# A change to a kernel

A Trainium2 kernel in raw Bass. Each change is traced through the code before it is run; then its result is given, and at the end why.

## The inputs

From the reference program:

~~~python
kernel_name = 'mk_gnn_preln_d2_gnn_r16_192b42'
~~~

The reference program's inputs, by name, type and shape:

~~~text
x: float32 [3125, 256]
src: int32 [100000]
dst: int32 [100000]
edge_attr_64: float32 [100000, 64]
edge_type_16: int32 [100000]
L0_gnn_W1: float32 [320, 256]
L0_gnn_b1: float32 [256]
L0_gnn_W2: float32 [256, 256]
L0_gnn_b2: float32 [256]
L0_gnn_Wg: float32 [320, 256]
L0_gnn_bg: float32 [256]
L0_gnn_gamma: float32 [256]
L0_gnn_beta: float32 [256]
L1_gnn_Wf: float32 [16, 256, 256]
L1_gnn_Wb: float32 [16, 256, 256]
L1_gnn_loop_weight: float32 [256, 256]
L1_gnn_forward_bias: float32 [256]
L1_gnn_backward_bias: float32 [256]
L1_gnn_self_bias: float32 [256]
~~~

## The kernel

This version passes the check below. Parts that the changes do not touch are left out, as marked.

~~~python
import concourse.bass as bass
from concourse import mybir
from contextlib import ExitStack
F32 = mybir.dt.float32
F32R = mybir.dt.float32r
I32 = mybir.dt.int32
ALU = mybir.AluOpType
ACT = mybir.ActivationFunctionType
AX = mybir.AxisListType
RMAX = bass.bass_isa.ReduceOp.max
P = 128
NODES, H, DE, RELS = 3125, 256, 64, 16
# ... lines 13 to 16 left out
J = 4
SE = J * P
ST = -(-EDGES // SE)
COLS = ST * J
HK = H // P
AW = H + 2
# ... lines 23 to 26 left out
GB = 5
# ... lines 28 to 36 left out
RR = COLS // RG
RP = ST // RG
GS = 4
# ... lines 40 to 50 stand in the diff
    proj = [nc.dram_tensor(f"proj{d}", (RELS * NPAD, H), F32, kind="Internal").ap() for d in range(2)]
    sorted1 = nc.dram_tensor("sorted1", (P, COLS), F32, kind="Internal").ap()
    sorted2 = nc.dram_tensor("sorted2", (P, COLS), F32, kind="Internal").ap()
    ctx = ExitStack()
    with ctx:
        def sb(name, shape, dt=F32):
            return ctx.enter_context(nc.sbuf_tensor(name, shape, dt))
# ... lines 58 to 61 left out
        res = sb("res", [P, NB, H])
        acc = sb("acc", [P, NB, AW])
        stats = sb("stats", [P, NB, 6])
        mv = sb("mv", [P, NB, 2])
        rstd = sb("rstd", [P, NB])
        nmr = sb("nmr", [P, NB])
        inv = sb("inv", [P, NB])
        eps_t = sb("eps_t", [P, 1])
        ones_c = sb("ones_c", [P, 1])
        ws = sb("ws", [P, 2, 2, 2 * H], F32R)
        w2s = ws[:, 0, :, :].rearrange("p c (k f) -> p c k f", k=HK)
        wbs = ws[:, 1, :, :]
        bias_k = sb("bias_k", [P, 2, H], F32R)
        ones_k = sb("ones_k", [P, P], F32R)
# ... lines 76 to 83 stand in the diff
        dst_f = sb("dst_f", [P, COLS])
        src_f = sb("src_f", [P, COLS])
        row_src = sb("row_src", [P, COLS], I32)
        src_t = sb("src_t", [P, COLS], I32)
        key = sb("key", [P, COLS])
        srt = sb("srt", [P, COLS])
        row_dst = sb("row_dst", [P, COLS], I32)
        tops = sb("tops", [P, 8 * S2])
        win = [sb(f"win{k}", [1, ST], I32) for k in range(2)]
        slot = sb("slot", [P, GS, J], I32)
        gslot = sb("gslot", [P, 2 * RF, J], I32)
        gslot2 = sb("gslot2", [P, RS, J], I32)
        onehot = sb("onehot", [P, 3, J, P])
        fa = sb("fa", [P, 10240])
        pbuf = fa[:, 0:4096].rearrange("p (a j f) -> p a j f", a=2, j=J)
        gate = fa[:, 4096:6144].rearrange("p (a j f) -> p a j f", a=2, j=J)
        ea = fa[:, 8192:8192 + SE].rearrange("p (a e) -> p a e", a=2)
# ... lines 101 to 104 left out
        w2raw = fa[:, 7232:7744]
        wtop = fa[:, 9216:10240].rearrange("p (k f) -> p k f", k=HK)
        bias_raw = fa[0:2, 6144:6144 + 2 * H].rearrange("p (d f) -> p d f", d=2)
# ... lines 108 to 115 stand in the diff
        wraw = fa[:, 8192:10240].rearrange("p (a k r f) -> p a k r f", a=2, k=HK, r=2)
        wred = fa[:, 6800:6800 + 2 * ST].rearrange("p (a s) -> p a s", a=2)
        ohf = onehot[:, :, :, :].rearrange("p a j n -> p a (j n)")
        wex = [t.rearrange("p (a s) -> p a s", a=2) for t in (ohf[0:1, 1, 0:2 * ST], fa[0:1, 7624:7624 + 2 * ST])]
        wall = [t.rearrange("p (a s) -> p a s", a=2) for t in (ohf[:, 2, 0:2 * ST], fa[:, 7232:7232 + 2 * ST])]
        hr = sb("hr", [P, 16896], F32R)
# ... lines 122 to 124 left out
        msg_all = hr[:, 5120:5120 + 4 * J * AW].rearrange("p (a c j f) -> p a c j f", a=2, c=2, j=J)
        msg_counts = hr[:, 5120:5120 + 4 * J * AW].bitcast(F32).rearrange("p (a c j f) -> p a c j f", a=2, c=2, j=J)[:, :, 0, :, H:AW]
        msg = msg_all[:, :, :, :, 0:H]
        onehot0 = hr[:, 9248:9248 + 3 * SE].rearrange("p (a j n) -> p a j n", a=3, j=J)
        hT = hr[:, 0:12800].rearrange("p (c k n) -> p c k n", c=2, k=HK)
        wsp = hr[:, 12800:16896].rearrange("p (a c k f) -> p a c k f", a=2, c=2, k=HK)
# ... lines 131 to 133 left out
        raw2 = hr[:, 0:RS * J * AW].bitcast(F32).rearrange("p (a j f) -> p a j f", a=RS, j=J)
        onehot2 = [fa[:, c:c + 2 * SE].rearrange("p (j n) -> p j n", j=J) for c in (8192, 9216, 4224, 5248, 2064, 3096)]
        further_onehot = fa[:, 6272:6272 + SE].rearrange("p (j n) -> p j n", j=J)
        PARTS = ((1, 0), (0, 1), (0, 0))
        pu = pb("pu", [P, HK, SE])
# ... lines 139 to 146 stand in the diff
        s_memset = sem("s_memset")
        s_x = [sem(f"s_xin{k}") for k in range(2)]
        s_wt = sem("s_wt")
# ... lines 150 to 188 left out
        s_gath = [[sem(f"s_gath{k}_{h}") for h in range((2, RF, RS)[k])] for k in range(3)]
# ... lines 190 to 199 left out
        s_mlo = sem("s_mlo")
        s_oh = [sem(f"s_oh{k}") for k in range(3)]
        s_agg = [sem(f"s_agg{k}") for k in range(3)]
        s_add = [sem(f"s_add{k}") for k in range(3)]
        s_xoh = [sem(f"s_xoh{k}") for k in range(3)]
        s_xadd = [sem(f"s_xadd{k}") for k in range(3)]
        s_ones = sem("s_ones")
        s_rows2 = sem("s_rows2")
        s_xagg = [sem(f"s_xagg{k}") for k in range(3)]
        s_self = sem("s_self")
        s_sb = sem("s_sb")
# ... lines 211 to 214 left out
        s_pev = [sem(f"s_pev{k}") for k in range(5)]
# ... lines 216 to 221 left out
        def past(s, n):
            return not isinstance(s, int) or s >= n
        def group(g):
            return range(GB * g, GB * (g + 1))
        def turned(k, b):
            bank = (pa[:, 0, 0:H], pa[:, 1, 0:H], pc[:, 2, :])[b % (3 if k else 2)]
            return bank.rearrange("p (k n) -> p k n", k=HK)
        def evacuate(eng, copy, q, b):
            n = b % 5
            eng.wait_ge(s_proj, NB * q + b + 1)
            if b >= 5:
# ... lines 233 to 239 stand in the diff
            with eng.Fori(0, ST // 2 - 1) as i:
                yield 2 * i + 2, 0, i + 1
                yield 2 * i + 3, 1, i + 1
        def windows_of(eng, k, s, n):
            _, words = nc.values_load_multi_w_load_instructions(
                win[k][0:1, bass.ds(s, n)], engines=(eng.engine,), min_val=0, max_val=(1 << 24) - 1,
                skip_runtime_bounds_check_because="the program packs them")
            return [(bounded(eng, w & 31), bounded(eng, (w >> 5) & 31), (w >> 10) & 0x3FFF) for w in words]
        def bounded(eng, v):
            return eng.snap(nc.s_assert_within(v, 0, NB - 1, skip_runtime_bounds_check_because="they are blocks' numbers"))
        def quads(eng):
            for n in range(GS):
                yield n, n, 0
            with eng.Fori(1, ST // GS) as i:
                for n in range(GS):
                    yield GS * i + n, n, i
        def sixteens(eng):
            def sixteen(i):
                for m in range(2 * RF):
                    yield 2 * RF * i + GS + m, (GS + m) % RF, 2 * i + (GS + m) // RF, (GS + m) % (2 * RF)
# ... lines 260 to 262 left out
            with eng.Fori(1, (ST - GS) // (2 * RF) - 1) as i:
                yield from sixteen(i)
            yield from sixteen((ST - GS) // (2 * RF) - 1)
        def twelves(eng):
            def twelve(i):
                for m in range(RS):
                    yield RS * i + GS + m, (GS + m) % RS, i + (GS + m) // RS
# ... lines 270 to 276 left out
        def _(sp):
# ... lines 278 to 288 left out
            for s, par, pair in supertiles(sp):
                if past(s, 2):
                    sp.wait_ge(s_eal, s - 1)
                sp.dma_start(ea[:, par, :], ea_t[bass.ds(s, 1), :, :].rearrange("o d e -> (o d) e")).then_inc(s_ea[par], 16)
            wv = Wrel.rearrange("(q r) (k p) f -> q p k r f", r=2, p=P)
            pv = [proj[d].rearrange("(q r b p) f -> q p b r f", r=2, b=NB, p=P) for d in range(2)]
            def load_weights(q, par):
                for kk in range(HK):
                    sp.dma_start(wraw[:, par, kk, :, :],
                                 wv[bass.ds(q, 1), :, kk, :, :].rearrange("q p r f -> (q p) r f")).then_inc(s_wrel[par], 16)
            def store_projections(q, d):
                for b in range(NB):
                    n = b % 5
                    sp.wait_ge(s_pev[n], 5 * q + b // 5 + 1)
                    sp.dma_start(pv[d][bass.ds(q - d * (NQ // 2), 1), :, b, :, :].rearrange("q p r f -> (q p) r f"),
                                 pstage[n]).then_inc(s_pst[n], 16)
# ... lines 305 to 314 left out
            sp.wait_ge(s_add[0], ST)
# ... lines 316 to 324 left out
            with sp.Fori(NQ // 4, NQ // 4 + 2) as i:
# ... lines 326 to 333 left out
            with sp.Fori(NQ // 4 + 2, NQ // 2 - 1) as i:
# ... lines 335 to 345 left out
        def _(pool):
            nc.gpsimd.iota(slot_iota, pattern=[[1, P]], base=0, channel_multiplier=0)
            nc.gpsimd.iota(slot_base, pattern=[[P, NB]], base=0, channel_multiplier=0)
            nc.gpsimd.memset(ident[:, :], 0.0).then_inc(s_pool, 1)
            pool.wait_ge(s_pool, 1)
            nc.gpsimd.affine_select(out=ident[:, :], in_=ident[:, :], compare_op=ALU.not_equal, fill=1.0,
                                    base=0, pattern=[[-1, P]], channel_multiplier=1).then_inc(s_memset, 1)
            def reduce_windows(k):
                pool.wait_ge(s_wmm[k], 1)
                nc.gpsimd.partition_all_reduce(wall[k].rearrange("p a s -> p (a s)"),
                                               wred.rearrange("p a s -> p (a s)"), P, RMAX).then_inc(s_wall[k], 1)
            for k in range(3):
                for c, more in ((s_xoh[k], 0), (s_xagg[k], 0), (s_xadd[k], 1)):
                    pool.sem_inc(c, NB + more)
            reduce_windows(0)
            for k in range(TS):
                pool.wait_ge(s_tabst[k], 16 * -(-(NB - k) // TS))
            pool.wait_ge(s_idx, 48)
            nc.gpsimd.tensor_copy(slot[:, 0:2, :].rearrange("p a j -> p (a j)"), src_t[:, 0:2 * J]).then_inc(s_plan, 1)
            pool.wait_ge(s_ready, 1)
            def gather_nodes(s, n):
                if past(s, 2):
                    pool.wait_ge(s_u, s - 1)
                    pool.wait_ge(s_gsum, s - 1)
                pool.wait_ge(s_plan, s if past(s, 2) else 1)
                pool.sem_inc(s_go, 1)
                for j in range(J):
                    if j == J // 2 and past(s, 3):
                        pool.wait_ge(s_msg, s - 2)
                        pool.sem_inc(s_go, 1)
                    pool.indirect_dma_start(pbuf[:, n % 2, j, :], None, ptab[:, :],
                                            bass.IndirectOffsetOnAxis(ap=slot[:, n, j:j + 1], axis=0)
                                            ).then_inc(s_gath[0][n % 2], 16)
                    if not isinstance(s, int) or s + 2 < ST:
                        of = s + 2 if isinstance(s, int) else pool.snap(nc.s_assert_within(s + 2, 0, ST - 1, skip_runtime_bounds_check_because="the last are left out"))
                        last = nc.gpsimd.tensor_copy(slot[:, (n + 2) % GS, j:j + 1], src_t[:, bass.ds(J * of + j, 1)])
# ... lines 382 to 385 left out
            with pool.Fori(1, ST // GS - 1) as i:
# ... lines 387 to 391 left out
            def copy_index(slots, at, j, rows, s, done):
                s = s if isinstance(s, int) else pool.snap(nc.s_assert_within(s, 0, ST - 1, skip_runtime_bounds_check_because="the last are left out"))
                last = nc.gpsimd.tensor_copy(slots[:, at, j:j + 1], rows[:, bass.ds(J * s + j, 1)])
                if j == J - 1:
                    last.then_inc(done, 1)
            def ends(s, ahead):
                return isinstance(s, int) and s + ahead >= ST
# ... lines 399 to 405 stand in the diff
                    pool.wait_ge(s_rows, s - RF + 2)
                else:
                    pool.wait_ge(s_rows, 1)
                    if s == RF - 1:
                        pool.wait_ge(s_self, NB)
                pool.sem_inc(s_go, 1)
                for j in range(J):
                    pool.indirect_dma_start(gbuf[n][:, j, :], None, proj[0][:, :],
                                            bass.IndirectOffsetOnAxis(ap=gslot[:, at, j:j + 1], axis=0)
                                            ).then_inc(s_gath[1][n], 16)
                    if not ends(s, RF):
                        copy_index(gslot, (at + RF) % (2 * RF), j, row_src, s + RF, s_rows)
            reduce_windows(1)
            nc.gpsimd.tensor_copy(gslot2[:, 0:RS - GS, :].rearrange("p a j -> p (a j)"), row_dst[:, 0:(RS - GS) * J]).then_inc(s_rows2, 1)
            for n in range(5):
                pool.wait_ge(s_pst[n], 16 * 5 * NQ)
            for s, n, rnd in twelves(pool):
                if past(s, RS):
                    pool.wait_ge(s_agg[2], s - RS + 2)
                pool.wait_ge(s_rows2, s - RS + GS + 2 if past(s, RS - GS) else 1)
                pool.sem_inc(s_go, 1)
                for j in range(J):
                    pool.indirect_dma_start(raw2[:, n, j, 0:H], None, proj[1][:, :],
                                            bass.IndirectOffsetOnAxis(ap=gslot2[:, n, j:j + 1], axis=0)
                                            ).then_inc(s_gath[2][n], 16)
                    if not ends(s, RS - GS):
                        if j == 0 and past(s, GS):
                            pool.wait_ge(s_gath[2][(n - GS) % RS], 16 * J * (rnd + 1 if n >= GS else rnd))
                        copy_index(gslot2, (n - GS) % RS, j, row_dst, s + RS - GS, s_rows2)
        @block.scalar
        def _(act):
# ... lines 437 to 439 left out
            def normalise(k, b, src, func):
                if k == 0 and b in (0, XA):
                    act.wait_ge(s_norm[k], 1 + b // XA)
                elif k == 2 and b % GB == 0:
                    act.wait_ge(s_norm[k], b // GB + 1)
# ... lines 445 to 459 left out
            def table_high(b):
# ... lines 461 to 463 left out
                nc.scalar.copy(hTt[:, b % 2, 0, :, :], pa[:, b % 2, 0:H].rearrange("p (k n) -> p k n", k=HK)).then_inc(s_thi, 1)
            act.wait_ge(s_wt, 64)
            nc.scalar.copy(wtops[:, 0, :, :], wtop).then_inc(s_wthi, 1)
# ... lines 467 to 475 left out
            def features_high(s, par, pair):
# ... lines 477 to 480 left out
                nc.scalar.copy(eas[:, par, 0, :], ea[:, par, :]).then_inc(s_eah, 1)
# ... lines 482 to 491 left out
            def messages_high(s, par):
                act.wait_ge(s_msg, s + 1)
                if past(s, 2):
                    act.wait_ge(s_add[0], s - 1)
                nc.scalar.copy(msg[:, par, 0, :, :], gate[:, par, :, :]).then_inc(s_mhi, 1)
# ... lines 497 to 507 left out
            with act.Fori(1, ST // GS - 1) as r:
# ... lines 509 to 511 left out
            def transposed_high(b):
                act.wait_ge(s_tr[1], b + 1)
                nc.scalar.copy(hT[:, 0, :, b * P:(b + 1) * P], turned(1, b)).then_inc(s_hhi, 1)
            def relations(i, next_i):
                for u in range(2):
                    if next_i is True or u == 0:
                        weights_high(2 * i + u + 1, 1 - u, i + u)
                    for b in range(NB):
                        evacuate(act, nc.scalar.copy, 2 * i + u, b)
            def weights_high(q, par, half):
                act.wait_ge(s_wrel[par], 16 * HK * (half + 1))
                if past(q, 2):
                    act.wait_ge(s_proj, NB * (q - 1))
                nc.scalar.copy(wsp[:, par, 0, :, :].rearrange("p k f -> p (k f)"),
                               wraw[:, par, :, :, :].rearrange("p k r f -> p (k r f)")).then_inc(s_whi, 1)
            def node_group(g):
                if g < NB // GB:
                    sqrt_var(1, g, GB * g, GB * (g + 1))
                if g == 0:
                    weights_high(0, 0, 0)
                for n in range(GB + 1):
                    if 1 <= g <= NB // GB and n < GB:
                        normalise(2, group(g - 1)[n], res, ACT.Relu)
                    if g >= 2 and n >= 1:
                        evacuate(act, nc.scalar.copy, 0, group(g - 2)[n - 1])
                    if 1 <= g <= NB // GB and n >= 1:
                        transposed_high(group(g - 1)[n - 1])
                if g < NB // GB:
                    sqrt_var(2, g, GB * g, GB * (g + 1))
                elif g == NB // GB:
                    weights_high(1, 1, 0)
            for g in range(NB // GB + 2):
                node_group(g)
            weights_high(2, 0, 1)
            for b in range(NB):
                evacuate(act, nc.scalar.copy, 1, b)
            with act.Fori(1, NQ // 4) as i:
                relations(i, True)
            with act.Fori(NQ // 4, NQ // 2 - 1) as i:
                relations(i, True)
            relations(NQ // 2 - 1, False)
            for b in range(NB):
                act.wait_ge(s_mean, b + 1)
                nc.scalar.copy(acc[:, b, :], iota[:, 0:1].to_broadcast([P, AW])).then_inc(s_zero[1], 1)
        @block.tensor
        def _(pe):
            def transposes(k, b):
# ... lines 559 to 562 left out
                for kk in range(HK):
                    last = nc.tensor.transpose(turned(k, b)[:, kk, :], acc[:, b, kk * P:(kk + 1) * P], ident[:, :])
                last.then_inc(s_tr[k], 1)
            def table(b):
# ... lines 567 to 569 left out
                for n, (a, c) in enumerate(PARTS):
# ... lines 571 to 597 left out
            def edge_products(s, par, pair):
                pe.wait_ge(s_eal, s + 1)
                if past(s, 1):
                    pe.wait_ge(s_gsum, s)
                for jj in range(2):
                    for n, (a, c) in enumerate(PARTS):
                        for h, half in enumerate(HALVES):
                            last = nc.tensor.matmul(pg[:, 2 * h + jj, :], eas[half, par, a, jj * P:(jj + 1) * P],
                                                    wbs[half, c, H:2 * H], start=(jj == n == 0), stop=(jj == 1 and n == 2))
                last.then_inc(s_g, 1)
                if past(s, 1):
                    pe.wait_ge(s_ulo, s)
                for kk in range(HK):
                    for n, (a, c) in enumerate(PARTS):
                        for h, half in enumerate(HALVES):
                            nc.tensor.matmul(pu[:, h, kk * SE // 2:(kk + 1) * SE // 2], wbs[half, c, kk * P:(kk + 1) * P],
                                             eas[half, par, a, :], start=(kk == n == 0), stop=False)
                if past(s, 2):
                    core_bias(s - 1)
                pe.wait_ge(s_gath[0][par], 16 * J * (pair + 1))
                for kk in range(HK):
                    for j in range(J):
                        at = kk * SE // 2 + j % 2 * P
                        last = nc.tensor.matmul(pu[:, j // 2, at:at + P], pbuf[:, par, j, kk * P:(kk + 1) * P],
                                                ident[:, :], is_transpose=True, start=False, stop=(kk == 1 and j % 2 == 1))
                last.then_inc(s_u, 1)
            def core(s, par):
                pe.wait_ge(s_ulo, s + 1)
                for jj in range(0, J, 2):
                    for j in (jj, jj + 1):
                        for n, (a, c) in enumerate(PARTS):
                            for kk in range(HK):
# ... lines 630 to 667 stand in the diff
                    for j in range(J):
                        last = nc.tensor.matmul(out[:, 0:AW], keys[:, j, :], raw2[:, n, j, :], start=(j == 0), stop=(j == J - 1))
                    return last
                pe.wait_ge(s_oh[2], s + 1)
                pe.wait_ge(s_gath[2][n], 16 * J * (rnd + 1))
                if past(s, 3):
                    pe.wait_ge(s_add[2], s - 2)
                for c in range(2):
                    last = products2(pair_sums[n % 3][:, c, :], onehot2[n % HS][:, :, c * P:(c + 1) * P])
                last.then_inc(s_agg[2], 1)
                with pe.If(hi > lo + 1):
                    with pe.Fori(lo + 2, hi + 1) as b:
                        pe.wait_ge(s_xadd[2], wx + b)
                        pe.wait_ge(s_xoh[2], wx + b)
                        products2(further_sums, further_onehot).then_inc(s_xagg[2], 1)
# ... lines 683 to 688 left out
            def l0_pair(i, first=False):
                w = ([None] if first else []) + windows_of(pe, 0, 2 * i - 3 + first, 3 - first)
                for u in range(2):
                    edge_products(2 * i + u, u, i)
                    if w[u] is not None:
                        sum_messages_further(1 - u, w[u])
                    core(2 * i - 1 + u, 1 - u)
                    sum_messages(2 * i - 2 + u, u, w[u + 1])
            l0_pair(1, first=True)
            with pe.Fori(2, ST // 2) as i:
                l0_pair(i)
            w = windows_of(pe, 0, ST - 3, 3)
            sum_messages_further(1, w[0])
            core_bias(ST - 1)
            core(ST - 1, 1)
            for u in range(2):
# ... lines 705 to 719 stand in the diff
                for u in range(2):
                    pe.wait_ge(s_wlo, 2 * i + u + 1)
                    for b in range(NB):
                        project(2 * i + u, u, b, 0)
            for g in range(NB // GB):
                for b in group(g):
# ... lines 726 to 728 left out
                for b in group(g):
# ... lines 730 to 734 left out
            with pe.Fori(1, NQ // 4) as i:
                forward_relations(i)
            pe.wait_ge(s_split, 2)
            for b in range(NB):
# ... lines 739 to 745 stand in the diff
                    pe.wait_ge(s_wlo, q + 1)
                    project(q, u, 0, 1)
                    for m in range(QS):
                        project(q, u, m + 1, 1)
# ... lines 750 to 756 stand in the diff
            for n, w in enumerate(w4):
                sum_backward(n, n, 0, w)
            with pe.Fori(0, (ST - GS) // RS) as i:
                for m, w in enumerate(windows_of(pe, 1, RS * i + GS, RS)):
                    sum_backward(RS * i + GS + m, (GS + m) % RS, i + (GS + m) // RS, w)
        @block.vector
        def _(dve):
# ... lines 764 to 780 left out
            def evacuate_hT(k, b):
# ... lines 782 to 786 left out
                else:
                    cols = slice(b * P, (b + 1) * P)
                    dve.wait_ge(s_hhi, b + 1)
                    nc.vector.tensor_tensor(hT[:, 1, :, cols], pt, hT[:, 0, :, cols], ALU.subtract).then_inc(s_hT[k], 1)
# ... lines 791 to 828 left out
            def store_table(b):
# ... lines 830 to 832 left out
                nc.vector.tensor_tensor(tstage[:, b % TS, :], pu[:, b % 2, :], brow[:, :], ALU.add).then_inc(s_tabc, 1)
# ... lines 834 to 859 left out
            for b in range(NB):
# ... lines 861 to 865 left out
                elif b == 2:
                    window_extremes(0, scr[0])
                elif b == 4:
# ... lines 869 to 871 left out
                elif b == 6:
                    ln_scales(0, 1, XA, NB)
                elif b == 8:
                    edge_tables()
                elif b == 11:
                    edge_rows()
                elif b == 14:
# ... lines 879 to 883 left out
            def add_gathered(s, par, pair):
                dve.wait_ge(s_g, s + 1)
                dve.wait_ge(s_gath[0][par], 16 * J * (pair + 1))
                if past(s, 2):
                    dve.wait_ge(s_mlo, s - 1)
                nc.vector.tensor_tensor(gate[:, par, :, :], pg[:, :, :], pbuf[:, par, :, H:2 * H], ALU.add).then_inc(s_gsum, 1)
# ... lines 890 to 892 left out
            def relu_low(s, par):
                dve.wait_ge(s_relu, s + 1)
# ... lines 895 to 907 stand in the diff
                                                      in1=keys[:, bass.ds(J * s, J)].unsqueeze(2).to_broadcast([P, J, width]),
                                                      op0=ALU.add, op1=ALU.is_equal)
            def messages(s, par):
                dve.wait_ge(s_core, s + 1)
                dve.wait_ge(s_gate, s + 1)
                nc.vector.tensor_tensor(gate[:, par, :, :], gate[:, par, :, :], pc[:, :, :], ALU.mult).then_inc(s_msg, 1)
            def messages_low(s, par):
                dve.wait_ge(s_mhi, s + 1)
                if past(s, 2):
# ... lines 917 to 943 stand in the diff
                if past(s, HS):
                    dve.wait_ge(s_agg[2], s - HS + 1)
                match_nodes(onehot2[n], iota_p, lo, s, src_f).then_inc(s_oh[2], 1)
            def add2(s, n, w):
                lo, hi, wx = w
                first = dve.snap(nc.s_assert_within(lo, 0, NB - 2, skip_runtime_bounds_check_because="the windows are kept two blocks wide"))
                dve.wait_ge(s_xadd[2], wx + lo + 2)
                if past(s, 1):
                    dve.wait_ge(s_add[2], s)
                dve.wait_ge(s_agg[2], s + 1)
                t = acc[:, bass.ds(first, 2), :]
                nc.vector.tensor_tensor(t, t, pair_sums[n % 3][:, :, 0:AW], ALU.add).then_inc(s_add[2], 1)
                with dve.If(hi > lo + 1):
                    with dve.Fori(lo + 2, hi + 1) as b:
                        dve.wait_ge(s_xadd[2], wx + b)
                        match_nodes(further_onehot, iota_p[:, 0:P], b, s, src_f).then_inc(s_xoh[2], 1)
                        dve.wait_ge(s_add[2], s + 1)
                        dve.wait_ge(s_xagg[2], wx + b)
                        t = acc[:, bass.ds(b, 1), :].rearrange("p o f -> p (o f)")
                        nc.vector.tensor_tensor(t, t, further_sums[:, 0:AW], ALU.add).then_inc(s_xadd[2], 1)
            def add_first(s, par, w):
                lo, hi, wx = w
                dve.wait_ge(s_xadd[0], wx + lo + 1)
                if past(s, 1):
                    dve.wait_ge(s_add[0], s)
                dve.wait_ge(s_agg[0], s + 1)
# ... lines 970 to 976 stand in the diff
                    dve.wait_ge(s_add[0], s + 1)
                    dve.wait_ge(s_xadd[0], wx + b)
                    dve.wait_ge(s_xagg[0], wx + b)
                    t = acc[:, bass.ds(b, 1), 0:AW].rearrange("p o f -> p (o f)")
                    nc.vector.tensor_tensor(t, t, pa[:, 1 - par, 0:AW], ALU.add).then_inc(s_xadd[0], 1)
                with dve.If(hi > lo):
# ... lines 983 to 989 stand in the diff
                link(nc.vector.tensor_tensor(part, part, beta_b[:, :].unsqueeze(1).to_broadcast([P, b1_ - b0, H]), ALU.add))
            add_beta(0, NB // 2 + 1)
# ... lines 992 to 1001 left out
            relu_low(0, 0)
            features_low(2, 0)
# ... lines 1004 to 1010 stand in the diff
                for u in range(2):
                    if not (last and u):
                        features_low(2 * i + u + 1, 1 - u)
                    add_gathered(2 * i + u, u, i)
                    relu_low(2 * i + u, u)
# ... lines 1016 to 1022 stand in the diff
            with dve.Fori(2, ST // 2 - 1) as i:
                l0_pair(i)
            l0_pair(ST // 2 - 1, last=True)
            w = windows_of(dve, 0, ST - 3, 3)
# ... lines 1027 to 1033 stand in the diff
            add_first(ST - 1, 1, w[2])
            add_further(ST - 1, 1, w[2])
            dve.wait_ge(s_xadd[0], w[2][2] + w[2][1] + 1)
            dve.wait_ge(s_add[0], ST)
            def inverse_degrees():
                link(nc.vector.tensor_scalar(inv[:, :], acc[:, :, H], 1.0, None, ALU.max))
                link(nc.vector.reciprocal(inv[:, :], inv[:, :]))
            def weights_low(q, par):
                dve.wait_ge(s_whi, q + 1)
                nc.vector.tensor_tensor(wsp[:, par, 1, :, :].rearrange("p k f -> p (k f)"),
                                        wraw[:, par, :, :, :].rearrange("p k r f -> p (k r f)"),
                                        wsp[:, par, 0, :, :].rearrange("p k f -> p (k f)"), ALU.subtract).then_inc(s_wlo, 1)
            def centre(g):
                dve.wait_ge(s_var[1], g + 1)
                for b in group(g):
                    last = nc.vector.scalar_tensor_tensor(out=acc[:, b, 0:H], in0=acc[:, b, 0:H], scalar=mv[:, b, 0:1],
                                                          in1=gamma_b[:, :], op0=ALU.subtract, op1=ALU.mult)
                link(last)
            def residual(g):
                dve.wait_ge(s_std[1], g + 1)
                link(nc.vector.reciprocal(rstd[:, GB * g:GB * (g + 1)], rstd[:, GB * g:GB * (g + 1)]))
                for b in group(g):
                    last = nc.vector.scalar_tensor_tensor(out=res[:, b, :], in0=acc[:, b, 0:H], scalar=rstd[:, b:b + 1],
                                                          in1=res[:, b, :], op0=ALU.mult, op1=ALU.add)
                last.then_inc(s_x1, 1)
            for g in range(NB // GB + 1):
                if g < NB // GB:
                    ln_statistics(1, acc, GB * g, GB * (g + 1))
# ... lines 1062 to 1085 left out
            nc.vector.memset(acc[:, :, :], 0.0).then_inc(s_zero[0], 1)
            nc.vector.tensor_tensor(res[:, :, :], res[:, :, :], sbias_b[:, :].unsqueeze(1).to_broadcast([P, NB, H]),
                                    ALU.add).then_inc(s_sb, 1)
            dve.wait_ge(s_zero[0], 1)
            dve.wait_ge(s_sb, 1)
            def sort_step(before, c):
                if not isinstance(before, int) or before > 0:
                    dve.wait_ge(s_sort, before)
                    dve.sem_inc(s_step, 1)
# ... lines 1095 to 1097 left out
                dve.sem_inc(s_step, 1)
                nc.vector.match_replace(out=key[:, :], in_to_replace=top, in_values=key[:, :], imm_value=0.0).then_inc(s_sort, 1)
            def keep_sorted(before, it, n):
# ... lines 1101 to 1103 left out
                nc.vector.tensor_copy(srt[:, bass.ds(8 * it, 8 * n)], tops[:, 0:8 * n]).then_inc(s_sort, 1)
# ... lines 1105 to 1119 left out
            def sort_region(i, u, half):
# ... lines 1121 to 1124 left out
                for c in range(2 * half, steps if half == QS // 2 - 1 else 2 * half + 2):
                    sort_step(before + 2 * c, c)
                if half == QS // 2 - 1:
# ... lines 1128 to 1131 left out
            with dve.Fori(1, NQ // 4) as i:
# ... lines 1133 to 1143 left out
            def block_of(t, b):
                return t[:, bass.ds(b, 1), 0:H].rearrange("p o f -> p (o f)")
            def mean(b, done):
                nc.vector.scalar_tensor_tensor(out=res[:, b, :], in0=acc[:, b, 0:H], scalar=inv[:, b:b + 1],
                                               in1=res[:, b, :], op0=ALU.mult, op1=ALU.add).then_inc(done, 1)
            def forward_bias(b):
                return nc.vector.scalar_tensor_tensor(out=res[:, b, :], in0=fbias_p, scalar=some[:, b:b + 1],
                                                      in1=res[:, b, :], op0=ALU.mult, op1=ALU.add)
            def backward_mean():
                inverse_degrees()
                for b in range(NB):
                    mean(b, s_final)
# ... lines 1156 to 1166 stand in the diff
                for u in range(2):
                    q = 2 * i + NQ // 2 + u
# ... lines 1169 to 1193 stand in the diff
                mean(b, s_mean)
            dve.wait_ge(s_mean, NB)
            for b in range(NB):
                last = forward_bias(b)
            link(last)
# ... lines 1199 to 1206 left out
            for n, w2 in enumerate(windows_of(dve, 1, 2, 2)):
                compare2(n + 2, n + 2, w2)
            backward(0, 0, windows_of(dve, 1, 0, 2 * GS), GS)
            with dve.Fori(0, (ST - GS) // HS - 1) as i:
                backward(HS * i + GS, GS, windows_of(dve, 1, HS * i + GS, HS + GS), GS)
            w = windows_of(dve, 1, ST - HS, HS)
            backward(ST - HS, GS, w, 0)
            w = w[-1]
            dve.wait_ge(s_xadd[2], w[2] + w[1] + 1)
            dve.wait_ge(s_add[2], ST)
# ... lines 1217 to 1219 left out
def kernel(**inputs):
# ... lines 1221 to 1223 left out
    def order(a, fill):
        a = np.asarray(a)
        full = np.full((ST * SE,) + a.shape[1:], fill, a.dtype)
# ... lines 1227 to 1251 left out
~~~

## The check

Each version is built for the chip and then run in the instruction-level simulator with its race detector on. The run must end, and the outputs must be finite and agree with the reference within bounds. A version can fail by a data race, a semaphore race, a deadlock, NaN or inf, wrong values, a read of memory that it has not written, or a refusal by the build. The simulator fills memory that was never written with NaN and refuses most reads of bytes that still belong to an earlier tile.

## Change 1, to the kernel above

~~~diff
--- before.py
+++ after.py
@@ -40,11 +40,12 @@
 QS = 24
 RS = 12
 HS = 6
-RF = 8
+RF = 6
+FB = 3
 assert ST == GS + QS * NQ // 2 and QS % GS == 0 and QS == NB - 1
 assert ST % 2 == 0 and NQ % 2 == 0 and NB % 5 == 0 and (NB - 1) % OB == 0
 assert ST % GS == 0 and COLS % RG == 0 and ST % RG == 0 and SI == S1 * (NQ // 2) + 2 == 2 * (S2 + QS)
-assert (ST - GS) % RS == 0 and (ST - GS) % (2 * RF) == 0 and 2 * QS % RF == 0
+assert (ST - GS) % RS == 0 and (ST - GS) % (2 * RF) == 0 and 2 * QS % RF == 0 and 2 * QS % FB == 0
 def gnn_program(nc, x, dst_l, src_l, typ_l, ea_t, W1, b1, W2, b2, Wg, bg, gamma, beta,
                 Wrel, Wl, fbias, bbias, sbias, out):
     ptab = nc.dram_tensor("ptab", (NPAD, 2 * H), F32, kind="Internal").ap()
@@ -76,8 +77,9 @@
         some = sb("some", [P, NB])
         rows_a = sb("rows_a", [P, 4 * H])
         brow, gamma_b, beta_b = rows_a[:, 0:2 * H], rows_a[:, 2 * H:3 * H], rows_a[:, 3 * H:4 * H]
-        rows_b = sb("rows_b", [P, 4 * H])
-        fbias_b, sbias_b = rows_b[:, 0:H], rows_b[:, H:2 * H]
+        fbias_b = sb("fbias_b", [P, H])
+        sbias_b = sb("sbias_b", [P, H])
+        onehot_f = sb("onehot_f", [P, J, P])
         ident = sb("ident", [P, P])
         iota = sb("iota", [P, P])
         base = sb("base", [P, NB])
@@ -108,8 +110,10 @@
         bias_raw2 = fa[DE:DE + 2, 6144:6144 + H].rearrange("p (d f) -> p d f", d=1)
         gbuf = [t.rearrange("p (j f) -> p j f", j=J) for t in
                 [fa[:, n * J * H:(n + 1) * J * H] for n in range(GS)]
-                + [rows_a[:, :], ws[:, 1, :, :].bitcast(F32).rearrange("p c f -> p (c f)"), rows_b[:, :],
-                   ws[:, 0, :, :].bitcast(F32).rearrange("p c f -> p (c f)")]]
+                + [ws[:, n, :, :].bitcast(F32).rearrange("p c f -> p (c f)") for n in (1, 0)]]
+        onehot1 = [onehot[:, n, :, :] for n in range(3)] + [onehot_f[:, :, :]] + [
+            rows_a[:, n * SE:(n + 1) * SE].rearrange("p (j n) -> p j n", j=J) for n in range(2)]
+        further_onehot1 = src_t[:, 0:SE].bitcast(F32).rearrange("p (j n) -> p j n", j=J)
         pstage = [fa[:, 4224 + n * 512:4736 + n * 512].rearrange("p (r f) -> p r f", r=2) for n in range(5)]
         wlraw = fa[:, 7232:7744]
         src_blk = fa[:, 7232:7232 + COLS]
@@ -139,8 +143,8 @@
         pg = pb("pg", [P, J, H])
         pc = pb("pc", [P, J, H])
         pa = pb("pa", [P, 2, SE])
-        pslots = [pu[:, 0, :], pu[:, 1, :], pg[:, 0:2, :].rearrange("p j f -> p (j f)"),
-                  pg[:, 2:4, :].rearrange("p j f -> p (j f)"), pc[:, 0:2, :].rearrange("p j f -> p (j f)")]
+        pslots = [pu[:, 0, :], pu[:, 1, :], pg[:, 0:2, :].rearrange("p j f -> p (j f)")]
+        sums1 = [pa[:, 0, 0:H], pa[:, 1, 0:H], pg[:, 2, :]]
         pair_sums = [pu[:, :, :], pg[:, :, :].rearrange("p (a j) f -> p a (j f)", a=2), pa[:, :, :]]
         further_sums = pc[:, 0:2, :].rearrange("p j f -> p (j f)")
         iota_p, fbias_p = pc[:, 2, :], pc[:, 3, :]
@@ -233,7 +237,7 @@
                 eng.wait_ge(s_pst[n], 16 * (5 * q + b // 5))
             elif past(q, 1):
                 eng.wait_ge(s_pst[n], 16 * 5 * q)
-            copy(pstage[n].rearrange("p r f -> p (r f)"), pslots[n]).then_inc(s_pev[n], 1)
+            copy(pstage[n].rearrange("p r f -> p (r f)"), pslots[b % 3]).then_inc(s_pev[n], 1)
         def supertiles(eng):
             yield 0, 0, 0
             yield 1, 1, 0
@@ -399,7 +403,6 @@
             nc.gpsimd.tensor_copy(gslot[:, 0:RF, :].rearrange("p a j -> p (a j)"), row_src[:, 0:RF * J]).then_inc(s_rows, 1)
             for n in range(5):
                 pool.wait_ge(s_pst[n], 16 * 5 * (NQ // 2))
-            pool.wait_ge(s_sb, 1)
             for s, n, rnd, at in sixteens(pool):
                 if past(s, RF):
                     pool.wait_ge(s_agg[1], s - RF + 2)
@@ -630,38 +633,42 @@
                                 last = nc.tensor.matmul(pc[:, j, :], uT[:, par, a, j // 2, kk, j % 2 * P:(j % 2 + 1) * P], w2s[:, c, kk, :],
                                                         start=False, stop=(j == jj + 1 and n == 2 and kk == HK - 1))
                 last.then_inc(s_core, 1)
-            def products(k, bank, at, parts):
-                keys = onehot if k else onehot0
+            def products(out, keys, parts):
                 todo = [(j, rows) for rows in parts for j in range(J)]
                 for n, (j, rows) in enumerate(todo):
                     _, _, width = rows.shape
-                    last = nc.tensor.matmul(pa[:, bank, 0:width], keys[:, at, j, :], rows[:, j, :],
+                    last = nc.tensor.matmul(out[:, 0:width], keys[:, j, :], rows[:, j, :],
                                             start=(n == 0), stop=(n == len(todo) - 1))
                 return last
-            def sum_edges(k, s, par, rows, arrived, w):
+            def counted(par):
+                return [msg_all[:, par, 0, :, :], msg[:, par, 1, :, :]]
+            def sum_messages(s, par, w):
                 lo, hi, wx = w
-                pe.wait_ge(s_oh[k], s + 1)
-                pe.wait_ge(*arrived)
+                pe.wait_ge(s_oh[0], s + 1)
+                pe.wait_ge(s_mlo, s + 1)
                 if past(s, 2):
-                    pe.wait_ge(s_add[k], s - 1)
-                pe.wait_ge(s_xadd[k], wx + lo + 1)
-                products(k, par, par, rows).then_inc(s_agg[k], 1)
-            def sum_further(k, par, rows, w):
+                    pe.wait_ge(s_add[0], s - 1)
+                pe.wait_ge(s_xadd[0], wx + lo + 1)
+                products(pa[:, par, :], onehot0[:, par, :, :], counted(par)).then_inc(s_agg[0], 1)
+            def sum_messages_further(par, w):
                 lo, hi, wx = w
                 with pe.If(hi > lo):
                     with pe.Fori(lo + 1, hi + 1) as b:
-                        pe.wait_ge(s_xadd[k], wx + b)
-                        pe.wait_ge(s_xoh[k], wx + b)
-                        products(k, 1 - par, 2, rows).then_inc(s_xagg[k], 1)
-            def counted(par):
-                return [msg_all[:, par, 0, :, :], msg[:, par, 1, :, :]]
-            def sum_messages(s, par, w):
-                sum_edges(0, s, par, counted(par), (s_mlo, s + 1), w)
-            def sum_messages_further(par, w):
-                sum_further(0, par, counted(par), w)
-            def sum_projections(k, s, n, rnd, w):
-                sum_edges(k, s, n % 2, [gbuf[n]], (s_gath[k][n], 16 * J * (rnd + 1)), w)
-                sum_further(k, n % 2, [gbuf[n]], w)
+                        pe.wait_ge(s_xadd[0], wx + b)
+                        pe.wait_ge(s_xoh[0], wx + b)
+                        products(pa[:, 1 - par, :], onehot0[:, 2, :, :], counted(par)).then_inc(s_xagg[0], 1)
+            def sum_projections(s, n, rnd, w):
+                lo, hi, wx = w
+                pe.wait_ge(s_oh[1], s + 1)
+                pe.wait_ge(s_gath[1][n], 16 * J * (rnd + 1))
+                if past(s, FB):
+                    pe.wait_ge(s_add[1], s - FB + 1)
+                products(sums1[n % FB], onehot1[n], [gbuf[n]]).then_inc(s_agg[1], 1)
+                with pe.If(hi > lo):
+                    with pe.Fori(lo + 1, hi + 1) as b:
+                        pe.wait_ge(s_xadd[1], wx + b)
+                        pe.wait_ge(s_xoh[1], wx + b)
+                        products(further_sums, further_onehot1, [gbuf[n]]).then_inc(s_xagg[1], 1)
             def sum_backward(s, n, rnd, w):
                 lo, hi, wx = w
                 def products2(out, keys):
@@ -705,15 +712,16 @@
                 sum_messages(ST - 2 + u, u, w[u + 1])
                 sum_messages_further(u, w[u + 1])
             def project(q, u, b, d):
-                n = b % 5
-                if b >= 5 or past(q, 1):
-                    pe.wait_ge(s_pev[n], 5 * q + b // 5)
+                if b >= 3:
+                    pe.wait_ge(s_pev[(b - 3) % 5], 5 * q + (b - 3) // 5 + 1)
+                elif past(q, 1):
+                    pe.wait_ge(s_pev[(4, 2, 3)[b]], 5 * q)
                 if d:
-                    nc.tensor.matmul(pslots[n].rearrange("p (r f) -> p r f", r=2), ones_k[:, :],
+                    nc.tensor.matmul(pslots[b % 3].rearrange("p (r f) -> p r f", r=2), ones_k[:, :],
                                      bias_k[:, 1:2, :].to_broadcast([P, 2, H]), start=True, stop=False)
                 for m, (a, c) in enumerate(PARTS):
                     for kk in range(HK):
-                        last = nc.tensor.matmul(pslots[n], hT[:, a, kk, b * P:(b + 1) * P], wsp[:, u, c, kk, :],
+                        last = nc.tensor.matmul(pslots[b % 3], hT[:, a, kk, b * P:(b + 1) * P], wsp[:, u, c, kk, :],
                                                 start=(not d and m == 0 and kk == 0), stop=(m == 2 and kk == HK - 1))
                 last.then_inc(s_proj, 1)
             def forward_relations(i):
@@ -739,7 +747,7 @@
                 own(b)
             pe.wait_ge(s_selfadd, NB)
             for n, w in enumerate(windows_of(pe, 0, 0, GS)):
-                sum_projections(1, n, n, 0, w)
+                sum_projections(n, n, 0, w)
             with pe.Fori(0, NQ // 4) as i:
                 for u in range(2):
                     q = 2 * i + NQ // 2 + u
@@ -750,7 +758,7 @@
                         t = QS * u + m
                         if m % GS == 0:
                             w = windows_of(pe, 0, 2 * QS * i + GS + t, GS)
-                        sum_projections(1, 2 * QS * i + GS + t, (GS + t) % RF, 2 * QS // RF * i + (GS + t) // RF, w[m % GS])
+                        sum_projections(2 * QS * i + GS + t, (GS + t) % RF, 2 * QS // RF * i + (GS + t) // RF, w[m % GS])
             pe.wait_ge(s_win[1], 1)
             w4 = windows_of(pe, 1, 0, GS)
             pe.wait_ge(s_ones, 1)
@@ -895,13 +903,20 @@
                 nc.vector.scalar_tensor_tensor(out=uT[:, par, 1, :, :, :].rearrange("p h k e -> p h (k e)"), in0=pu[:, :, :], scalar=0.0,
                                                in1=uT[:, par, 0, :, :, :].rearrange("p h k e -> p h (k e)"),
                                                op0=ALU.max, op1=ALU.subtract).then_inc(s_ulo, 1)
-            def one_hot(k, s, par, keys, w):
+            def one_hot(s, par, w):
                 lo, hi, wx = w
                 if past(s, 2):
-                    dve.wait_ge(s_agg[k], s - 1)
-                compare(k, par, lo, s, keys).then_inc(s_oh[k], 1)
-            def compare(k, at, b, s, keys):
-                return match_nodes((onehot0, onehot)[k][:, at, :, :], iota_p[:, 0:P] if k else iota[:, :], b, s, keys)
+                    dve.wait_ge(s_agg[0], s - 1)
+                compare(par, lo, s).then_inc(s_oh[0], 1)
+            def compare(at, b, s):
+                return match_nodes(onehot0[:, at, :, :], iota[:, :], b, s, dst_f)
+            def compare1(s, n, w):
+                lo, hi, wx = w
+                if past(s, RF):
+                    dve.wait_ge(s_agg[1], s - RF + 1)
+                match_nodes(onehot1[n], iota_p[:, 0:P], lo, s, dst_f).then_inc(s_oh[1], 1)
+            def further1(b, s):
+                match_nodes(further_onehot1, iota_p[:, 0:P], b, s, dst_f).then_inc(s_xoh[1], 1)
             def match_nodes(out, numbers, b, s, keys):
                 _, _, width = out.shape
                 return nc.vector.scalar_tensor_tensor(out=out, in0=numbers.unsqueeze(1).to_broadcast([P, J, width]), scalar=base[:, bass.ds(b, 1)],
@@ -917,27 +932,27 @@
                     dve.wait_ge(s_add[0], s - 1)
                 nc.vector.tensor_tensor(msg[:, par, 1, :, :], gate[:, par, :, :], msg[:, par, 0, :, :],
                                         ALU.subtract).then_inc(s_mlo, 1)
-            def add_sums(k, s, par, keys, width, w):
+            def add1(s, n, w):
                 lo, hi, wx = w
                 def add_block(b):
-                    dve.wait_ge(s_add[k], s + 1)
-                    dve.wait_ge(s_xadd[k], wx + b)
-                    dve.wait_ge(s_xagg[k], wx + b)
-                    t = acc[:, bass.ds(b, 1), 0:width].rearrange("p o f -> p (o f)")
-                    nc.vector.tensor_tensor(t, t, pa[:, 1 - par, 0:width], ALU.add).then_inc(s_xadd[k], 1)
+                    dve.wait_ge(s_add[1], s + 1)
+                    dve.wait_ge(s_xadd[1], wx + b)
+                    dve.wait_ge(s_xagg[1], wx + b)
+                    t = acc[:, bass.ds(b, 1), 0:H].rearrange("p o f -> p (o f)")
+                    nc.vector.tensor_tensor(t, t, further_sums[:, 0:H], ALU.add).then_inc(s_xadd[1], 1)
                 with dve.If(hi > lo):
-                    compare(k, 2, bounded(dve, lo + 1), s, keys).then_inc(s_xoh[k], 1)
-                dve.wait_ge(s_xadd[k], wx + lo + 1)
+                    further1(bounded(dve, lo + 1), s)
+                dve.wait_ge(s_xadd[1], wx + lo + 1)
                 if past(s, 1):
-                    dve.wait_ge(s_add[k], s)
-                dve.wait_ge(s_agg[k], s + 1)
-                t = acc[:, bass.ds(lo, 1), 0:width].rearrange("p o f -> p (o f)")
-                nc.vector.tensor_tensor(t, t, pa[:, par, 0:width], ALU.add).then_inc(s_add[k], 1)
+                    dve.wait_ge(s_add[1], s)
+                dve.wait_ge(s_agg[1], s + 1)
+                t = acc[:, bass.ds(lo, 1), 0:H].rearrange("p o f -> p (o f)")
+                nc.vector.tensor_tensor(t, t, sums1[n % FB], ALU.add).then_inc(s_add[1], 1)
                 with dve.If(hi > lo):
                     with dve.If(hi > lo + 1):
                         with dve.Fori(lo + 2, hi + 1) as b:
                             add_block(b - 1)
-                            compare(k, 2, b, s, keys).then_inc(s_xoh[k], 1)
+                            further1(b, s)
                     add_block(hi)
             def compare2(s, n, w):
                 lo, hi, wx = w
@@ -970,7 +985,7 @@
                 t = acc[:, bass.ds(lo, 1), 0:AW].rearrange("p o f -> p (o f)")
                 nc.vector.tensor_tensor(t, t, pa[:, par, 0:AW], ALU.add).then_inc(s_add[0], 1)
                 with dve.If(hi > lo):
-                    compare(0, 2, bounded(dve, lo + 1), s, dst_f).then_inc(s_xoh[0], 1)
+                    compare(2, bounded(dve, lo + 1), s).then_inc(s_xoh[0], 1)
             def add_further(s, par, w):
                 lo, hi, wx = w
                 def add_block(b):
@@ -983,7 +998,7 @@
                     with dve.If(hi > lo + 1):
                         with dve.Fori(lo + 2, hi + 1) as b:
                             add_block(b - 1)
-                            compare(0, 2, b, s, dst_f).then_inc(s_xoh[0], 1)
+                            compare(2, b, s).then_inc(s_xoh[0], 1)
                     add_block(hi)
             def add_beta(b0, b1_):
                 part = res[:, b0:b1_, :]
@@ -1004,7 +1019,7 @@
             add_gathered(1, 1, 0)
             relu_low(1, 1)
             messages(0, 0)
-            one_hot(0, 0, 0, dst_f, windows_of(dve, 0, 0, 1)[0])
+            one_hot(0, 0, windows_of(dve, 0, 0, 1)[0])
             messages_low(0, 0)
             def l0_pair(i, first=False, last=False):
                 w = ([None] if first else []) + windows_of(dve, 0, 2 * i - 3 + first, 4 - first)
@@ -1016,7 +1031,7 @@
                     if w[u] is not None:
                         add_further(2 * i + u - 3, 1 - u, w[u])
                     messages(2 * i - 1 + u, 1 - u)
-                    one_hot(0, 2 * i - 1 + u, 1 - u, dst_f, w[u + 2])
+                    one_hot(2 * i - 1 + u, 1 - u, w[u + 2])
                     add_first(2 * i - 2 + u, u, w[u + 1])
                     messages_low(2 * i - 1 + u, 1 - u)
             l0_pair(1, first=True)
@@ -1027,7 +1042,7 @@
             add_further(ST - 3, 1, w[0])
             add_beta(NB // 2 + 1, NB)
             messages(ST - 1, 1)
-            one_hot(0, ST - 1, 1, dst_f, w[2])
+            one_hot(ST - 1, 1, w[2])
             add_first(ST - 2, 0, w[1])
             messages_low(ST - 1, 1)
             add_further(ST - 2, 0, w[1])
@@ -1156,11 +1171,8 @@
             for b in range(NB):
                 add_own(b)
             dve.wait_ge(s_selfadd, NB)
-            w = windows_of(dve, 0, 0, GS)
-            one_hot(1, 0, 0, dst_f, w[0])
-            for n in range(1, GS):
-                one_hot(1, n, n % 2, dst_f, w[n])
-                add_sums(1, n - 1, 1 - n % 2, dst_f, H, w[n - 1])
+            for n, w in enumerate(windows_of(dve, 0, 0, GS)):
+                compare1(n, n, w)
             with dve.Fori(0, NQ // 4) as i:
                 with dve.If(i > NQ // 4 - 2):
                     order_by_source()
@@ -1169,25 +1181,28 @@
                     for m in range(QS):
                         s = 2 * QS * i + GS + QS * u + m
                         if m % GS == 0:
-                            w = windows_of(dve, 0, s - 1, GS + 1)
+                            w = windows_of(dve, 0, s - GS, 2 * GS)
                         if m % 2 == 1:
                             with dve.If(i < 2):
                                 sort_region(i, u, m // 2)
-                        one_hot(1, s, m % 2, dst_f, w[m % GS + 1])
-                        add_sums(1, s - 1, 1 - m % 2, dst_f, H, w[m % GS])
+                        compare1(s, (GS + QS * u + m) % RF, w[m % GS + GS])
+                        add1(s - GS, (QS * u + m) % RF, w[m % GS])
                         if m == 1 and u == 0:
                             weights_low(q + 1, 1)
                         elif m == 1:
                             with dve.If(i < NQ // 4 - 1):
                                 weights_low(q + 1, 0)
-            w = windows_of(dve, 0, ST - 1, 1)[0]
+            w = windows_of(dve, 0, ST - GS, GS)
+            for n in range(GS - 1):
+                add1(ST - GS + n, (ST - GS + n) % RF, w[n])
+            w = w[-1]
             windows(1)
             dve.wait_ge(s_win[1], 1)
             for n in range(5):
                 dve.wait_ge(s_pst[n], 16 * 5 * NQ)
             for n, w2 in enumerate(windows_of(dve, 1, 0, 2)):
                 compare2(n, n, w2)
-            add_sums(1, ST - 1, 1, dst_f, H, w)
+            add1(ST - 1, (ST - 1) % RF, w)
             dve.wait_ge(s_xadd[1], w[2] + w[1] + 1)
             dve.wait_ge(s_add[1], ST)
             for b in range(NB):
~~~

### Trace

1. Hunks, in order.
   - Constants: RF 8→6, new FB=3, wider assert.
   - SBUF: `rows_b` is split into `fbias_b` and `sbias_b`, and `onehot_f` is added.
   - `gbuf` becomes four `fa` slices plus `ws[:,1]` and `ws[:,0]`. `onehot1` has six buffers, two of them in `rows_a`. `further_onehot1` lies over `src_t[:, 0:SE]`.
   - PSUM: `pslots` goes from 5 to 3. `sums1` is pa bank 0, pa bank 1 and pg[:,2,:].
   - `evacuate` reads `pslots[b % 3]`, still counting on `s_pev[b % 5]`.
   - Pool loses its wait on `s_sb`.
   - PE: `products`, `sum_messages` and `sum_projections` are rewritten. `project` gets new `s_pev` waits.
   - DVE: `one_hot`, `compare1`, `further1` and `add1` run four supertiles ahead. The call sites follow.

2. Space. `rows_b` held 4·256·4 = 4096 bytes per partition. The new tiles take 1024 + 1024 + 2048 = 4096. `gslot` falls from 256 to 192 bytes. SBUF does not grow.

3. Sizes: QS=24 and `QS == NB - 1` give NB=25. RELS=16 with two relations per q and two directions gives NQ=16, so ST = 4+24·8 = 196. 192%12=0, 48%6=0 and 48%3=0, so the assert holds. `sixteens` with RF=6 ends at s = 12·15+4+11 = 195.

4. Pool gathers. At s=6, `gbuf[0]` is rewritten after `s_agg[1] >= 2`. Product 1 follows the further products of s=0 on the PE, and MATMULs complete in order as the Trainium skill's TensorE page states, so the old rows are read by then. At s = RF-1 = 5 the wait on `s_self` now guards `gbuf[5]`, which is `ws[:,0]`, the same half that index 7 guarded before. The removed `s_sb` wait covered `rows_b`, which no gather writes any more.

5. `onehot1`. `compare1(s)` rewrites slot s%6 after `s_agg[1] >= s-5`, meaning product s-6 is done. The further products read `further_onehot1`, not this slot. `rows_a` is reused by DVE writes, behind the printed `gamma_b` read in `centre` on that same engine. Pool's last index copy from `src_t` is counted on `s_plan`, and the last gather waits on it. Whether `order_by_source` uses `src_t` is left out.

6. PSUM banks for the sums. pg[:,2,:] is in pg's second bank and `pslots[2]` is in its first. `further_sums` is pc's first bank; `iota_p` is in its second. At s=3 the PE waits `s_add[1] >= 1`, from `add1(0)`, which DVE issues after `compare1(4)` with no blocking wait printed there. At a middle step s, the PE needs `add1(s-3)`, issued at DVE step s+1 after `compare1(s+1)`, which asks only for `s_agg[1] >= s-4`. No cycle arises there. At the end, pg is reused by `sum_backward(1)`, which waits for `compare2(1)`. That is issued behind `add1(194)`, the last reader of `sums1[2]`.

7. `project` counts. For b≥3 the wait is `s_pev[(b-3) % 5] >= 5q+(b-3)//5+1`, exactly the evacuation of b-3 in the same slot. For b=0,1,2 of q≥1 the previous users are b=24, 22 and 23, on semaphores 4, 2 and 3, each at 5q. The numbers are right. What is shortened is the distance: block b now needs the evacuation of b-3, where it needed b-5.

8. Does every evacuation come early enough in ACT's stream for that distance? In `node_group(g)`, for each n≥1, ACT issues `evacuate(... group(g - 2)[n - 1])` and then `transposed_high(group(g - 1)[n - 1])`. By hand:
   - g=1: normalise 0..4, `transposed_high` 0..4, no evacuation.
   - g=2: normalise(5); normalise(6); evacuate(0,0); `transposed_high(5)`; normalise(7); evacuate(0,1); `transposed_high(6)`; and so on.

   So evacuate(0,1) stands behind `transposed_high(5)`, which waits `act.wait_ge(s_tr[1], b + 1)`, that is `s_tr[1] >= 6`, or transpose 5 on the PE.

9. The PE side for q=0 is `for g in range(NB // GB)` with two successive `for b in group(g)` loops, whose bodies are left out. `turned(1, b)` offers three transpose banks, and a projection needs `hT` of its own block. Transposes and projections therefore stand in separate five-block loops, as the two headers suggest. Then project(0,·,0..4) are issued either right after transposes 0..4, or at the head of the next g before transposes 5..9. In both cases project 4 precedes transpose 5. The opposite order, transposes 5..9 ahead of projects 0..4, would need `transposed_high(5)` before transpose 8 reuses its bank. That copy sits behind evacuate(0,0), which waits for project 0, so the passing code cannot be so ordered.

10. Running it: projects 0, 1 and 2 take the three slots with no wait. Project 3 waits `s_pev[0] >= 1`. ACT reaches evacuate(0,0) after two normalisations, so this passes. Project 4 waits `s_pev[1] >= 1`, from evacuate(0,1). ACT stands before it at `transposed_high(5)`, waiting for `s_tr[1] >= 6`. Transpose 5 is behind project 4 in the PE's stream. ACT waits on PE and PE on ACT, and neither wait can be met. With five slots, projects 0..4 had no wait at q=0, so a group of GB=5 fitted.

11. Could another engine evacuate? Every printed `evacuate` call passes `act`. Could the left-out bodies interleave project b-5 with transpose b in one loop? That alone would avoid the cycle, but the second loop over the same group would then have little to do. The diff changes neither these loops nor `node_group`.

12. Weighing: buffers, counts and the late forward pipeline close. The three-slot ring against five-block groups does not. The cycle is independent of timing and comes in the first projections, before any of the new sums run. The forecast is a hang, with doubt only over the unseen bodies of the two PE loops.

Verdict before the run: it deadlocks (chance of passing: 10 in 100).

### Result

The version deadlocked.

~~~text
DeadlockException: Deadlock detected!
simulate(): machine quiescent with 30 timeline(s) still parked — deadlock:
  core 0 I-12265: parked on SemWait { wait: SyncWait { sync_type: semaphore, id: 136, ant_name: Some("s_tr1"), wait_mode: sem_ge_imm, wait_value: Some(6), wait_reg: None }, receive_overhead_ns: 11 }
  core 0 I-1522: parked on SemWait { wait: SyncWait { sync_type: semaphore, id: 214, ant_name: Some("s_zero0"), wait_mode: sem_ge_imm, wait_value: Some(1), wait_reg: None }, receive_overhead_ns: 35 }
  core 0 I-20599: parked on SemWait { wait: SyncWait { sync_type: semaphore, id: 220, ant_name: Some("s_pev1"), wait_mode: sem_ge_reg, wait_value: None, wait_reg: Some("SP_tmp_157") }, receive_overhead_ns: 0 }
  core 0 I-4046: parked on SemWait { wait: SyncWait { sync_type: semaphore, id: 136, ant_name: Some("s_tr1"), wait_mode: sem_ge_imm, wait_value: Some(6), wait_reg: None }, receive_overhead_ns: 8 }
[cut]
~~~

## Trying a fix

Step 10 found this fault: `s_tr1` with value 6 is ACT's wait in `transposed_high(5)`, and SP's park on `s_pev1` shows `evacuate(0,1)` missing. A repair can put each group's first two evacuations ahead of the next group's first `transposed_high`; the three slots can stay.

~~~diff
--- before.py
+++ after.py
@@ -536,6 +536,7 @@
                     if 1 <= g <= NB // GB and n < GB:
                         normalise(2, group(g - 1)[n], res, ACT.Relu)
-                    if g >= 2 and n >= 1:
-                        evacuate(act, nc.scalar.copy, 0, group(g - 2)[n - 1])
+                    if g >= 2 and 1 <= n < GB:
+                        for m in ((0, 1) if n == 1 else (n,)):
+                            evacuate(act, nc.scalar.copy, 0, group(g - 2)[m])
                     if 1 <= g <= NB // GB and n >= 1:
                         transposed_high(group(g - 1)[n - 1])
~~~

Evacuations 0 and 1 now precede `transposed_high(5)`, so projects 3 and 4 finish and transpose 5 can issue. Later groups repeat this, and each block is still evacuated once, in order. The moved copies wait only for projections of an already transposed group and for earlier stores. Doubt remains over faults the hang hid, chiefly `order_by_source` beside `further_onehot1` in `src_t`, and the new backward pipeline. Chance of passing: 77 in 100.

The patched version stopped with an error in the simulator.

~~~text
ValueError: sem-ge-reg wait on semaphore #195 (s_agg1) compares with register DVE_tmp_13025 = -1, which the hardware reads as unsigned 4294967295. A wait value must be between 0 and 2147483647.
~~~

### A second try, on top of the first

The hang is gone: DVE now reaches the backward loop, and a fault that the hang hid shows there. In `compare1`, `past(s, RF)` is true for any register `s`, so `s_agg[1]` is compared with `s - RF + 1`. The loop starts at `s = GS = 4`, and with `RF` cut to 6 the value is 4 - 6 + 1 = -1. That new wait set it off. A repair can supply a count that is never negative and still covers product `s - 6`. `s - RF + 2` is 0 at `s = 4` and asks for product `s - 5`. `add1(s - 5)`, issued one step earlier, already waited for exactly that count, `s - 4`, so nothing is blocked. In the loops the printed waits in `add1` and `sum_projections` give at least 0 and 2.

~~~diff
--- before.py
+++ after.py
@@ -915,5 +915,5 @@
                 lo, hi, wx = w
                 if past(s, RF):
-                    dve.wait_ge(s_agg[1], s - RF + 1)
+                    dve.wait_ge(s_agg[1], s - RF + 2)
                 match_nodes(onehot1[n], iota_p[:, 0:P], lo, s, dst_f).then_inc(s_oh[1], 1)
             def further1(b, s):
~~~

The register now holds 0 at `s = 4` and `s - 4` after that, and every such count was already awaited by the preceding `add1`, so neither a negative value nor a new cycle arises. The wait is stricter by one, so no one-hot slot is rewritten early. Doubt remains over left-out code that may still use `src_t` or `rows_a`, and over the pipeline's later steps, which no run has yet reached. Chance of passing: 76 in 100.

The patched version passed the check.

The passing run confirms both patches together. The first alone got past the hang and stopped with the error above; the second was not run alone, and the patched version was not run on a chip. The first try reads SP's park on `s_pev1` as `evacuate(0,1)` missing, but the message prints a register there and not its value, so that reading leans on the unrolled order as well. Both faults are cured. `transposed_high(5)` now also stands behind evacuate(0,1), so ACT gives up some freedom there. The second try's "issued one step earlier" holds only from `s = 5`: at `s = 4` no `add1` has run and the count is 0. From then on the stricter wait adds no order. What the tries call the backward pipeline and loop is the sum over `proj[0]`, which runs beside the projections of the other direction; the backward sums are those of `sum_backward`. The cut of `RF` is not what made the value negative: with `RF` = 8 the new wait would start at -3.

## Why change 1 failed

The first rule is from the code: in-order waits form a cycle. The old ACT order also stood in the passing kernel, where five slots let projects 0 to 4 run at q=0 without any `s_pev` wait. The PE's order rests partly on left-out loop bodies, for which step 9 gives grounds. A chip running these streams would hang too (not run).

The second rule is that a wait value computed in a register has to be a count from the first pass of its loop. `past` answers true for every register value, so it does not skip the early ones. Before the change, `one_hot` waited with `s - 1`, which is 3 where the loop begins. The change made the ring of one-hot buffers, RF = 6, longer than the GS = 4 supertiles that are handled before the loop. By the message, the hardware reads the negative value as a huge unsigned count, one that `s_agg[1]` does not reach.

The trace in hindsight. The forecast of the hang was right. Step 8 decided it by unrolling ACT's order in `node_group`, and step 10 closed the cycle at project 4; both hold, and moving the evacuations removed the hang.

Recounted: the `s_pev` waits of step 7, the unrolling of step 8 and ST=196.

The trace missed the second fault. Step 5 reads `s_agg[1] >= s-5` as "product s-6 is done" without trying the first loop step, and step 6 says that `add1(0)` comes after `compare1(4)` "with no blocking wait printed there". The wait in `compare1(4)` is printed, with a value of -1. So step 12's "buffers, counts and the late forward pipeline close" was too wide.

Step 1 misstates the DVE change: only `compare1` runs four supertiles ahead, of `add1`, while `one_hot` keeps its place in the first layer and `further1` is issued inside `add1`.

Step 9 rested on the left-out PE loop bodies and on an unseen bank wait before transpose 8; the runs agree with it. Step 5 left `order_by_source` open; the patched version passed with `further_onehot1` still over `src_t`, so the check found no conflict there.

To carry over. When a ring of buffers between two engines gets shorter, unroll both in-order streams around the first group and check that each release the producer now needs is issued before any wait of the consumer for work that the producer issues only after that release. When a ring gets longer than the part peeled off before a loop, put the loop's first index into each wait value and check that it is not negative.
